# A change to a kernel

A Trainium2 kernel in raw Bass. Each change is traced through the code before it is run; then its result is given, and at the end why.

## The inputs

From the reference program:

~~~python
kernel_name = 'mk_adaln_d2_jaxref_r8_9ad184'
~~~

The reference program's inputs, by name, type and shape:

~~~text
L0_attn_x: float32 [8, 512, 128]
L0_ffn_shared_w1: float32 [512, 128]
L0_ffn_shared_b1: float32 [512]
L0_ffn_shared_w2: float32 [128, 512]
L0_ffn_shared_b2: float32 [128]
L0_ffn_router_w: float32 [8, 128]
L0_ffn_router_b: float32 [8]
L0_ffn_spec_w1: float32 [8, 512, 128]
L0_ffn_spec_b1: float32 [8, 512]
L0_ffn_spec_w2: float32 [8, 128, 512]
L0_ffn_spec_b2: float32 [8, 128]
L0_c: float32 [8, 128]
L0_wmod: float32 [128, 768]
L1_attn_W_qkv: float32 [16, 128, 24]
L1_attn_W_out: float32 [16, 8, 128]
L1_ffn_wf: float32 [128, 128]
L1_ffn_uf: float32 [128, 128]
L1_ffn_bf: float32 [128]
L1_ffn_wi: float32 [128, 128]
L1_ffn_ui: float32 [128, 128]
L1_ffn_bi: float32 [128]
L1_ffn_wc: float32 [128, 128]
L1_ffn_uc: float32 [128, 128]
L1_ffn_bc: float32 [128]
L1_ffn_wo: float32 [128, 128]
L1_ffn_uo: float32 [128, 128]
L1_ffn_bo: float32 [128]
L1_ffn_in_c: float32 [128]
L1_c: float32 [8, 128]
L1_wmod: float32 [128, 768]
~~~

## The kernel

This version passes the check below. Parts that the changes do not touch are left out, as marked.

~~~python
from contextlib import ExitStack
import numpy as np
import concourse.bass as bass
from concourse import mybir
F32 = mybir.dt.float32
F32R = mybir.dt.float32r
BF16 = mybir.dt.bfloat16
ALU = mybir.AluOpType
ACT = mybir.ActivationFunctionType
AX_X = mybir.AxisListType.X
P = 128
NB = 8
S = 512
D = 128
NT = S // P
NE = 9
NR = NE - 1
FF = 512
NC = FF // P
NU = NE * NC
VCH = (3,)
LAG = 3
RING = 6
NH = 16
HD = D // NH
LN_EPS = 1e-5
SIM_EPS = 1e-8
TINY = 1e-37
BIG = 1e30
NPART = 3
KROWS = NPART * NPART * HD
KMAX = KROWS + NPART
VW = 32
FG = 4
MAX_UNITS = [(0, (0, 1, 2, 3)), (1, (0, 1)), (1, (2, 3))] + [(t, (n,)) for t in (2, 3) for n in range(4)]
NM = NH // 4 * len(MAX_UNITS)
UNITS = [u for n in (0, 2) for u in (((n, 0, 0),), ((n, 1, 0), (n, 3, 3 * P)), ((n + 1, 0, 0),),
                                     ((n + 1, 1, 0), (n + 1, 3, 3 * P)), ((n, 2, 0), (n + 1, 2, 2 * P)))]
# ... lines 39 to 46 stand in the diff
A_TH, A_HT, A_COMB, A_RBC, A_EXP, A_OT = 5, 7, 10, 13, 19, 25
P_RSTD1, P_NORM, P_RSTD2 = 1, 8, 28
Y_AT = 8
def wait_low(eng, s, b, i):
    e, c = divmod(i, NC)
    mine = [j for j in range(NC) if (j in VCH) == (c in VCH)]
    eng.wait_ge(s["glv" if c in VCH else "gl"], NE * len(mine) * b + len(mine) * e + mine.index(c) + 1)
class Chain:
    def __init__(self, eng, sem, per, start=0):
        self.eng, self.sem, self.per, self.start = eng, sem, per, start
        self.base, self.n = start, 0
    def batch(self, b):
        assert self.n in (0, self.per), (self.n, self.per)
        self.base, self.n = self.start + b * self.per, 0
    def did(self, ins):
        ins.then_inc(self.sem, 1)
        self.n += 1
    def wait(self):
        self.eng.wait_ge(self.sem, self.base + self.n)
def layer0(nc, ins, X, modT, dram, out, stop):
    modrow_d, comb_d = dram("modrow_d", [NB, 4 * D]), dram("comb_d", [NR, S])
    with ExitStack() as ctx:
        def sb(name, shape, dt=F32):
            return ctx.enter_context(nc.sbuf_tensor(name, shape, dt))
        def sem(name):
            return ctx.enter_context(nc.semaphore("a_" + name))
        ident, ones, rank = sb("ident", [P, P]), sb("ones", [P, P]), sb("rank", [P, NR])
        w1h, w1l = sb("w1h", [P, NE, FF], F32R), sb("w1l", [P, NE, FF], F32R)
        w2h, w2l = sb("w2h", [P, NE, NC, D], F32R), sb("w2l", [P, NE, NC, D], F32R)
        b1, b2 = sb("b1", [P, NE, NC]), sb("b2", [P, NE])
        rw, rb = sb("rw", [P, NR]), sb("rb", [P, NR])
        cT, silu = sb("cT", [P, 2, NB]), sb("silu", [P, 2, NB])
        wmod = sb("wmod", [P, 2, 6, D])
        gmag = sb("gmag", [P, 2, NB])
        modrow, rmag = sb("modrow", [NB, 4, D]), sb("rmag", [NB, 2, D])
        BC = sb("BC", [P, NB, 4, D])
        half, eps, tiny = sb("half", [P, NT]), sb("eps", [P, NT]), sb("tiny", [P, NT])
        xs, x1 = sb("xs", [P, NT, D]), sb("x1", [P, NT, D])
        stats, mv, rstd = sb("stats", [P, NT, 6]), sb("mv", [P, NT, 2]), sb("rstd", [P, NT])
        n_tok, h_tok = sb("n_tok", [P, NT, D]), sb("h_tok", [P, NT, D])
        hT, rbc, oT = sb("hT", [P, S]), sb("rbc", [P, S]), sb("oT", [P, S])
        z_tok = oT[:, :].rearrange("p (t d) -> p t d", t=NT)
        n2, rn = sb("n2", [P, NT]), sb("rn", [P, NT])
        diag = sb("diag", [P, NT, P])
        R = sb("R", [P, NT, S])
        esum, rsum = sb("esum", [P, NT]), sb("rsum", [P, NT])
        h2T = sb("h2T", [P, S])
        h2h, h2l = sb("h2h", [P, S], F32R), sb("h2l", [P, S], F32R)
        L, Lb, key = sb("L", [P, NT, NR]), sb("Lb", [P, NT, NR]), sb("key", [P, NT, NR])
        sel1, sel2, comb = sb("sel1", [P, NT, NR]), sb("sel2", [P, NT, NR]), sb("comb", [P, NT, NR])
# ... lines 97 to 104 left out
        PS = ctx.enter_context(nc.psum_tensor("PS", [P, 8, 512], F32))
        AUX = PS[:, 0, :]
        def dots_bank(j):
            return PS[:, 1 + j % 2, :]
        def g_bank(i):
            return PS[:, 3 + i % 3, :]
        def y_bank(e):
            return PS[:, 6 + e % 2, :]
# ... lines 113 to 123 left out
        def _(sp):
# ... lines 125 to 143 left out
            def share_weights(b):
# ... lines 145 to 147 left out
                if isinstance(b, int) and b == 0:
# ... lines 149 to 166 left out
        def _(pool):
# ... lines 168 to 208 left out
            def pair(b, after=True):
                for i in range(NU):
                    low_part(b, i)
                    if after:
# ... lines 213 to 226 left out
        def _(act):
            act.wait_ge(s["early"], EARLY)
            act.activation(silu[:, :, :], cT[:, :, :], ACT.Tanh, scale=0.5).then_inc(s["tanhc"], 1)
            def copy_hT(b):
                act.wait_ge(s["hT_ps"], b + 1)
                act.copy(hT[:, :], AUX).then_inc(s["hT"], 1)
# ... lines 233 to 235 left out
            def copy_norms(b):
                act.wait_ge(s["rbc_ps"], b + 1)
                act.copy(rbc[:, :], AUX).then_inc(s["rbc"], 1)
# ... lines 239 to 242 left out
            def copy_oT(b):
                act.wait_ge(s["oT_ps"], b + 1)
                act.copy(oT[:, :], AUX).then_inc(s["oT"], 1)
# ... lines 246 to 248 left out
            def copy_combT(b):
                act.wait_ge(s["combT_ps"], b + 1)
                act.copy(combT[:, :], PS[0:NR, 1, :]).then_inc(s["combT"], 1)
            def gelu(b, i):
                e, c = divmod(i, NC)
                act.wait_ge(s["mm1"], NU * b + i + 1)
                if not (isinstance(b, int) and b == 0 and i < RING):
# ... lines 256 to 258 left out
            for e in range(NE):
                act.wait_ge(s[f"staged{e % 2}"], 32 * (e // 2) + 32)
                act.copy(w1h[:, e, :], stage[:, e % 2, 0, :]).then_inc(s["whi"], 1)
                act.copy(w2h[:, e, :, :].rearrange("p c d -> p (c d)"), stage[:, e % 2, 1, :]).then_inc(s["whi"], 1)
# ... lines 263 to 270 left out
            def pair(b, after=True):
                for i in range(NU):
# ... lines 273 to 277 left out
                    if after:
# ... lines 279 to 291 left out
        def _(pe):
            pe.wait_ge(s["early"], EARLY)
            pe.wait_ge(s["silu"], 1)
            for bank, k0, k1 in ((1, 0, 4), (2, 4, 6)):
                pe.matmul(PS[0:NB, bank, 0:(k1 - k0) * D], silu[:, 0, :],
                          wmod[:, 0, k0:k1, :].rearrange("p k d -> p (k d)"), start=True, stop=True)
            for l in range(2):
                for k in range(6):
                    i = pe.matmul(PS[:, 3, (l * 6 + k) * NB:(l * 6 + k + 1) * NB], wmod[:, l, k, :], silu[:, l, :],
                                  start=True, stop=True)
            i.then_inc(s["modps"], 1)
            def transposes(src, ready, bank=0):
                for t in range(NT):
                    i = pe.transpose(PS[:, bank, t * P:(t + 1) * P], src[:, t, :], ident[:, :])
# ... lines 306 to 309 left out
            def dots(b, j):
# ... lines 311 to 313 left out
                if j == 0 and not (isinstance(b, int) and b == 0):
                    pe.wait_ge(s["combT"], b)
                pe.matmul(dots_bank(j), hT[:, j * P:(j + 1) * P], hT[:, :], start=True, stop=True).then_inc(s["dots"], 1)
            def share_norms(b):
                pe.wait_ge(s["diag"], b + 1)
                pe.wait_ge(s["hT"], b + 1)
                for t in range(NT):
                    i = pe.matmul(PS[:, 0, t * P:(t + 1) * P], ones[:, :], diag[:, t, :], start=True, stop=True)
# ... lines 322 to 333 left out
            def router(b):
                pe.wait_ge(s["h2T"], b + 1)
                for t in range(NT):
                    i = pe.matmul(PS[:, 1, t * NR:(t + 1) * NR], h2T[:, t * P:(t + 1) * P], rw[:, :],
                                  start=True, stop=True)
                i.then_inc(s["logit_ps"], 1)
            def transpose_comb(b):
                pe.wait_ge(s["comb"], b + 1)
                for t in range(NT):
                    i = pe.transpose(PS[0:NR, 1, t * P:(t + 1) * P], comb[:, t, :], ident[:, :])
# ... lines 344 to 347 left out
            def first_product(b, i):
                e, c = divmod(i, NC)
                if i == 0:
                    pe.wait_ge(s["split"], b + 1)
                if isinstance(b, int) and b == 0 and c == 0:
                    pe.wait_ge(s["wlo"], e + 1)
                if not (isinstance(b, int) and b == 0 and i < 3):
# ... lines 355 to 359 left out
            def second_product(b, i):
                e, c = divmod(i, NC)
                wait_low(pe, s, b, i)
                if c == 0 and not (isinstance(b, int) and b == 0 and e < 2):
# ... lines 364 to 378 left out
            def pair(b, before=True, after=True):
                for i in range(NU):
# ... lines 381 to 387 left out
                    if before and i == T_Z:
                        transpose_z(b - 1)
                    if after:
# ... lines 391 to 394 left out
                        if T_DOTS <= i < T_DOTS + NT:
                            if before and i == T_DOTS + 1:
# ... lines 397 to 408 left out
            pair(0, before=False)
            with pe.Fori(1, NB - 1) as b:
                pair(b)
            pair(NB - 1, after=False)
            transpose_z(NB - 1)
        @block.vector
        def _(dve):
# ... lines 416 to 418 left out
            first.did(dve.scalar_tensor_tensor(out=silu[:, :, :], in0=silu[:, :, :], scalar=1.0, in1=cT[:, :, :],
                                               op0=ALU.add, op1=ALU.mult))
            first.wait()
            dve.tensor_scalar(silu[:, :, :], silu[:, :, :], 0.5, None, ALU.mult).then_inc(s["silu"], 1)
            dve.wait_ge(s["modps"], 1)
            def gate(dst, src, mag):
                first.did(dve.tensor_scalar(dst, src, 0.0, 2.0, ALU.is_ge, ALU.mult))
                first.wait()
                first.did(dve.scalar_tensor_tensor(out=mag, in0=dst, scalar=-1.0, in1=src, op0=ALU.add, op1=ALU.mult))
# ... lines 428 to 430 left out
                return dve.scalar_tensor_tensor(out=dst, in0=dst, scalar=-1.0, in1=mag, op0=ALU.add, op1=ALU.mult)
            ps_row = PS[0:NB, 1:3, :].rearrange("p a (k d) -> p (a k) d", d=D)
# ... lines 433 to 436 left out
            ps_T = PS[:, 3, 0:12 * NB].rearrange("p (l k b) -> p l k b", l=2, k=6)
# ... lines 438 to 456 left out
            def normalize(src, nth, b):
                dve.wait_ge(s["rstd"], 2 * b + nth)
                dve.wait_ge(s["stat"], 2 * b + nth)
                for t in range(NT):
                    i = dve.tensor_scalar(n_tok[:, t, :], src[:, t, :], mv[:, t, 0:1], rstd[:, t:t + 1],
                                          ALU.subtract, ALU.mult)
# ... lines 463 to 467 left out
            def tokens(b):
                ch.did(normalize(xs, 1, b))
                ch.wait()
                ch.did(dve.tensor_tensor(h_tok[:, :, :], n_tok[:, :, :], rows(1, b), ALU.mult))
                ch.wait()
                dve.tensor_tensor(h_tok[:, :, :], h_tok[:, :, :], rows(0, b), ALU.add).then_inc(s["htok"], 1)
            def norm_diagonals(b):
                dve.wait_ge(s["rn"], b + 1)
                for t in range(NT):
                    i = dve.tensor_scalar(diag[:, t, :], ident[:, :], rn[:, t:t + 1], None, ALU.mult)
                i.then_inc(s["diag"], 1)
            def products_of_norms(b):
                dve.wait_ge(s["rbc"], b + 1)
                for j in range(NT):
                    i = dve.tensor_scalar(R[:, j, :], rbc[:, :], rn[:, j:j + 1], 1.0 / SIM_EPS, ALU.mult, ALU.min)
                i.then_inc(s["R"], 1)
            def similarities(b, j):
                dve.wait_ge(s["dots"], NT * b + j + 1)
                dve.wait_ge(s["R"], b + 1)
                dve.tensor_tensor(R[:, j, :], dots_bank(j), R[:, j, :], ALU.mult).then_inc(s["sim"], 1)
            def attention_out(b):
# ... lines 489 to 492 left out
                for t in range(NT):
                    i = dve.scalar_tensor_tensor(out=n_tok[:, t, :], in0=PS[:, 0, t * P:(t + 1) * P],
                                                 scalar=rsum[:, t:t + 1], in1=h_tok[:, t, :], op0=ALU.mult, op1=ALU.add)
                ch.did(i)
                ch.wait()
                ch.did(dve.tensor_tensor(n_tok[:, :, :], n_tok[:, :, :], rows(2, b), ALU.mult))
# ... lines 499 to 502 left out
                ch.did(dve.tensor_scalar(X[:, b, :, :], x1[:, :, :], 1.0, None, ALU.mult))
            def second_tokens(b):
                normalize(x1, 2, b).then_inc(s["n2tok"], 1)
            def second_modulation(b):
                dve.wait_ge(s["h2_ps"], b + 1)
                dve.tensor_scalar(h2T[:, :], AUX, modT[:, 0, 4, bass.ds(b, 1)], modT[:, 0, 3, bass.ds(b, 1)], ALU.mult,
                                  ALU.add).then_inc(s["h2T"], 1)
            def split_h2(b):
                dve.wait_ge(s["h2T"], b + 1)
                if not (isinstance(b, int) and b == 0):
# ... lines 513 to 520 left out
            def first_largest(sel, src, top):
# ... lines 522 to 526 left out
                mo.did(dve.tensor_tensor(key[:, :, :], key[:, :, :], ranks, ALU.mult))
# ... lines 528 to 531 left out
            def route_first(b):
                mo.batch(b)
                dve.wait_ge(s["logit_ps"], b + 1)
                mo.did(dve.tensor_tensor(L[:, :, :], PS[:, 1, 0:NT * NR].rearrange("p (t e) -> p t e", t=NT),
                                         rb[:, :].unsqueeze(1).broadcast_to([P, NT, NR]), ALU.add))
                first_largest(sel1, L, m1)
            def route_second(b):
                mo.wait()
                mo.did(dve.scalar_tensor_tensor(out=Lb[:, :, :], in0=sel1[:, :, :], scalar=-BIG, in1=L[:, :, :],
                                                op0=ALU.mult, op1=ALU.add))
# ... lines 542 to 544 left out
            def route_weights(b):
                dve.wait_ge(s["th"], b + 1)
                dve.tensor_scalar(w1st[:, :], th[:, :], 0.5, 0.5, ALU.mult, ALU.add)
                mo.did(dve.tensor_scalar(w2nd[:, :], th[:, :], -0.5, 0.5, ALU.mult, ALU.add))
                mo.wait()
                mo.did(dve.tensor_tensor(sel1[:, :, :], sel1[:, :, :], each(w1st), ALU.mult))
                mo.did(dve.tensor_tensor(sel2[:, :, :], sel2[:, :, :], each(w2nd), ALU.mult))
                mo.wait()
                dve.tensor_tensor(comb[:, :, :], sel1[:, :, :], sel2[:, :, :], ALU.add).then_inc(s["comb"], 1)
            def high_part(b, i):
                dve.wait_ge(s["g"], NU * b + i + 1)
                if not (isinstance(b, int) and b == 0 and i < RING):
# ... lines 557 to 562 left out
            def expert_out(b, e):
                dve.wait_ge(s["mm2"], NU * b + NC * (e + 1))
                if e == 0:
                    if not (isinstance(b, int) and b == 0):
# ... lines 567 to 572 left out
                dve.scalar_tensor_tensor(out=tmp[:, e % 2, :], in0=y_bank(e), scalar=b2[:, e:e + 1],
                                         in1=WB[:, e - 1, :], op0=ALU.add, op1=ALU.mult).then_inc(s["y_used"], 1)
            def finish(b):
                dve.wait_ge(s["z_ps"], b + 1)
                dve.tensor_tensor(z_tok[:, :, :], PS[:, 2, :].rearrange("p (t d) -> p t d", t=NT), rows(3, b),
                                  ALU.mult).then_inc(s["z_used"], 1)
# ... lines 579 to 592 left out
            def pair(b, before=True, after=True):
                for i in range(NU):
# ... lines 595 to 601 left out
                    if before and i == V_Z:
                        finish(b - 1)
                    if after:
# ... lines 605 to 624 left out
                if after:
                    split_h2(b + 1)
                expert_out(b, NE - 1)
            pair(0, before=False)
            with dve.Fori(1, NB - 1) as b:
                pair(b)
            pair(NB - 1, after=False)
            finish(NB - 1)
def layer1(nc, ins, out, X, modT, dram, stop):
    q_d, k_d = dram("q_d", [NPART, HD, NH, S], BF16), dram("k_d", [NPART, NPART, HD, NH, S], BF16)
    mx_d, o_d = dram("mx_d", [NPART, NH * S], BF16), dram("o_d", [2, P, S])
    with ExitStack() as ctx:
        def sb(name, shape, dt=F32):
            return ctx.enter_context(nc.sbuf_tensor(name, shape, dt))
        def sem(name):
            return ctx.enter_context(nc.semaphore("b_" + name))
# ... lines 641 to 643 left out
        wq, wout = sb("wq", [P, 3, D]), sb("wout", [P, D])
# ... lines 645 to 649 left out
        h3 = sb("h3", [P, S])
        qf, kf, left = sb("qf", [P, S]), sb("kf", [P, S]), sb("left", [P, S])
        q3, k3 = sb("q3", [P, NPART, S], BF16), sb("k3", [P, NPART, S], BF16)
        QST, KST = sb("QST", [KMAX, 2, NH, S], BF16), sb("KST", [KMAX, 2, NH, S], BF16)
        VA = sb("VA", [P, 2, NT, NH, VW])
        nm = sb("nm", [P, 2, NH, NT])
        nmT, nleft = sb("nmT", [NH * NT, P]), sb("nleft", [NH * NT, P])
        nm3 = sb("nm3", [NH * NT, NPART, P], BF16)
        W = sb("W", [P, 2, UG, S])
        OT = sb("OT", [P, 2, S])
        Z, rz, zT = sb("Z", [P, HD + 1, S // HD]), sb("rz", [P, S // HD]), sb("zT", [P, S])
        stat4, mv4, rstd4 = sb("stat4", [P, NT, 6]), sb("mv4", [P, NT, 2]), sb("rstd4", [P, NT])
        n4 = sb("n4", [P, NT, D])
        h4 = sb("h4", [P, S])
        gates, cst = sb("gates", [P, 3, S]), sb("cst", [P, S])
        keep, new = sb("keep", [P, S]), sb("new", [P, S])
        XO, cu = sb("XO", [P, NB, S]), sb("cu", [P, S])
        PS = ctx.enter_context(nc.psum_tensor("PB", [P, 8, S], F32))
        B0, B1, B2 = PS[:, 0, :], PS[:, 1, :], PS[:, 2, :]
        OUT = (6, 7)
        names = ("loads wsum const eyes zero onesrow st3 rs3 n3 h3_ps h3 q_ps qf k_ps kf q3 k3 qd kd qst v_ps va sc mx nm_ps"
                 " nmT nm3 mxd mxs sT w pv po od z zT x3_ps x3 st4 rs4 n4 h4_ps h4 g_ps gate xo c cu_ps cu pre th hg"
                 " f_ps fin store pool_b dve_p dve_f dve_m dve_t").split()
        s = {n: sem(n) for n in names}
        block = ctx.enter_context(nc.Block())
        loads = [(eye[:, :], ins["ident"]), (wout[:, :], ins["wout"]),
                 (wq[:, :, :], ins["wq"]), (maskf[:, :, :], ins["mask"]), (gw[:, :, :], ins["gw"]),
                 (gbias[:, :], ins["gbias"])]
        LOADS = 16 * len(loads)
        def bodies(eng, body):
            body(0, 0, False, True)
            with eng.Fori(0, (NB - 2) // 2) as r:
                for k in range(2):
                    body(2 * r + k + 1, (k + 1) % 2, True, True)
            body(NB - 1, (NB - 1) % 2, True, False)
        @block.sync
        def _(sp):
            for dst, src in loads:
                sp.dma_start(dst, src).then_inc(s["loads"], 16)
            sp.wait_ge(s["const"], 1)
            for par in range(2):
                sp.dma_start(KST[KROWS:KMAX, par, :, :],
                             ones16[:, :].unsqueeze(1).broadcast_to([NPART, NH, S])).then_inc(s["onesrow"], 16)
            def stack(b, par):
                sp.wait_ge(s["q3"], b + 1)
                sp.dma_start(q_d.rearrange("s h n q -> (h n) s q"), q3[:, :, :]).then_inc(s["qd"], 16)
                sp.wait_ge(s["k3"], b + 1)
                for sq in range(NPART):
                    sp.dma_start(k_d[:, sq].rearrange("s h n q -> (h n) s q"), k3[:, :, :]).then_inc(s["kd"], 16)
                sp.wait_ge(s["qd"], 16 * b + 16)
                for sk in range(NPART):
                    sp.dma_start(QST[sk * NPART * HD:(sk + 1) * NPART * HD, par, :, :].rearrange("p n q -> p (n q)"),
                                 q_d.rearrange("s h n q -> (s h) (n q)")).then_inc(s["qst"], 16)
                sp.wait_ge(s["kd"], 48 * b + 48)
                sp.dma_start(KST[0:KROWS, par, :, :].rearrange("p n q -> p (n q)"),
                             k_d.rearrange("k s h n q -> (k s h) (n q)")).then_inc(s["qst"], 16)
            def share_maxima(b, par):
                sp.wait_ge(s["nm3"], b + 1)
# ... lines 708 to 720 stand in the diff
            share_maxima(0, 0)
# ... lines 722 to 729 stand in the diff
                    sp.wait_ge(s["fin"], FG * r + k + 1)
                    sp.dma_start(out[FG * r + k].rearrange("(t p) d -> p t d", p=P),
                                 X[:, FG * r + k, :, :]).then_inc(s["store"], 16)
            sp.wait_ge(s["store"], 16 * NB)
        @block.gpsimd
        def _(pool):
            pool.memset(half[:, :], -0.5)
            pool.memset(eps[:, :], LN_EPS)
            pool.memset(one[:, :], 1.0)
            pool.memset(nm[:, :, :, :], 0.0)
            pool.memset(ones16[:, :], 1.0).then_inc(s["const"], 1)
            pool.memset(VA[:, :, :, :, :], 0.0).then_inc(s["zero"], 1)
            pool.wait_ge(s["zero"], 1)
            for j in range(4):
                c = (j % 3) * (HD + 1) + HD
                i = pool.memset(VA[:, :, :, 4 * j:4 * j + 4, c:c + 1].rearrange("p a k n o -> p (a k) (n o)"), 1.0)
            i.then_inc(s["zero"], 1)
            ch = Chain(pool, s["pool_b"], 1)
            ch4 = Chain(pool, s["dve_p"], 1)
            def inverse_root(ch, dst, src, ready):
                ch.did(pool.tensor_tensor(dst, src, eps[:, :], ALU.add))
                ch.wait()
                pool.tensor_tensor(dst, dst, half[:, :], ALU.pow).then_inc(ready, 1)
            def rstd_third(b):
                ch.batch(b)
                pool.wait_ge(s["st3"], b + 1)
                inverse_root(ch, rstd3[:, :], mv3[:, :, 1], s["rs3"])
            def rstd_fourth(b):
                ch4.batch(b)
                pool.wait_ge(s["st4"], b + 1)
                inverse_root(ch4, rstd4[:, :], mv4[:, :, 1], s["rs4"])
            pool.wait_ge(s["const"], 1)
            rstd_third(0)
            def body(b, par, before, after):
                if after:
                    rstd_third(b + 1)
                if before:
                    rstd_fourth(b - 1)
            bodies(pool, body)
            rstd_fourth(NB - 1)
        @block.scalar
        def _(act):
            act.wait_ge(s["loads"], LOADS)
            def copy_q(b):
                act.wait_ge(s["q_ps"], b + 1)
# ... lines 775 to 791 stand in the diff
                    act.activation(gates[:, k, :], PS[:, k, :], ACT.Tanh, bias=gbh[:, k:k + 1] if k < 2 else gbias[:, 2:3],
                                   scale=0.5 if k < 2 else 1.0).then_inc(s["gate"], 1)
                act.wait_ge(s["g_ps"], 4 * b + 4)
                act.activation(XO[:, b, :] if isinstance(b, int) else XO[:, b, :], B0, ACT.Identity,
                               bias=gbias[:, 3:4]).then_inc(s["xo"], 1)
            copy_q(0)
            copy_k(0)
            def body(b, par, before, after):
                for v in range(NV):
                    exps(b, v)
                    if after and v == B_Q:
                        copy_q(b + 1)
                    if after and v == B_K:
# ... lines 805 to 811 stand in the diff
            act.copy(cu[:, :], PS[:, 4, :]).then_inc(s["cu"], 1)
            with act.Fori(0, NB // FG) as r:
                for k in range(FG):
                    act.wait_ge(s["pre"], FG * r + k + 1)
                    act.activation(W[:, 0, k, :], W[:, 0, k, :], ACT.Tanh).then_inc(s["th"], 1)
        @block.tensor
        def _(pe):
            pe.wait_ge(s["loads"], LOADS)
            pe.wait_ge(s["const"], 1)
            pe.matmul(PS[:, 0, 0:1], wout[:, :], one[:, :], start=True, stop=True).then_inc(s["wsum"], 1)
            def tiles(v):
                return v[:, :].rearrange("p (t q) -> p t q", t=NT)
            def transposes(bank, src, ready):
                for t in range(NT):
                    i = pe.transpose(bank[:, t * P:(t + 1) * P], src[:, t, :], eye[:, :])
                i.then_inc(ready, 1)
            def transpose_third(b):
                pe.wait_ge(s["n3"], b + 1)
                transposes(B0, n3, s["h3_ps"])
            def project_q(b):
# ... lines 832 to 843 stand in the diff
                if u == 0:
                    pe.wait_ge(s["qst"], 64 * b + 64)
                if u >= 2:
                    pe.wait_ge(s["mx"], NM * b + u - 1)
                cols = (t + 1) * P
                for i, n in enumerate(heads):
                    n += 4 * g4
                    c0 = i * cols
                    bank = PS[:, 1 + u % 2, :]
                    pe.matmul(bank[:, c0:c0 + cols], QST[0:KROWS, par, n, t * P:(t + 1) * P], KST[0:KROWS, par, n, 0:cols],
                              start=True, stop=False)
                    last = pe.matmul(bank[:, c0 + t * P:c0 + cols], eye16[:, :], mask16[:, :], start=False, stop=True)
                last.then_inc(s["sc"], 1)
            def transpose_maxima(b):
                pe.wait_ge(s["mx"], NM * b + NM)
                pe.transpose(PS[:, 0, 0:P], nm[:, :, :, :].rearrange("p a n t -> p (a n t)"), eye[:, :]).then_inc(s["nm_ps"], 1)
            def scores(b, par, v):
                if v == 0:
                    pe.wait_ge(s["mxs"], 16 * b + 16)
                    if not (isinstance(b, int) and b == 0):
                        pe.wait_ge(s["w"], NV * b)
                elif v >= 3:
                    pe.wait_ge(s["w"], NV * b + v - 2)
                for n, k, c0 in UNITS[v % UG]:
                    n += 4 * (v // UG)
                    bank, cols = PS[:, 3 + v % 3, :], (NT - k) * P
                    pe.matmul(bank[:, c0:c0 + cols], KST[:, par, n, k * P:(k + 1) * P], QST[:, par, n, k * P:S],
                              start=True, stop=False)
                    last = pe.matmul(bank[:, c0:c0 + P], eye16[:, :], maskT16[:, :], start=False, stop=True)
                last.then_inc(s["sT"], 1)
# ... lines 874 to 880 stand in the diff
                    for quad in range(4):
                        u, c0 = WHERE[quad, k]
                        last = pe.matmul(PS[32 * quad:32 * quad + 32, OUT[j // 3], k * P:S], VA[:, par, k, 4 * j + quad, :],
                                         W[:, j % 2, u, c0:c0 + (NT - k) * P], start=(k == 0 and j in (0, 3)),
# ... lines 885 to 890 stand in the diff
                pe.wait_ge(s["n4"], b + 1)
                transposes(B2, n4, s["h4_ps"])
            def gate_sums(b, k):
                if k == 0:
                    pe.wait_ge(s["h4"], b + 1)
                    pe.wait_ge(s["c"], b + 1)
                if k == 3:
                    pe.wait_ge(s["gate"], 3 * b + 1)
                    pe.matmul(B0, gw[:, 6, :], h4[:, :], start=True, stop=True).then_inc(s["g_ps"], 1)
                    return
                pe.matmul(PS[:, k, :], gw[:, 2 * k, :], h4[:, :], start=True, stop=False)
                pe.matmul(PS[:, k, :], gw[:, 2 * k + 1, :], cst[:, :], start=False, stop=True).then_inc(s["g_ps"], 1)
            pe.wait_ge(s["eyes"], 1)
            transpose_third(0)
            project_q(0)
            project_k(0)
            project_v(0)
            pe.wait_ge(s["onesrow"], 32)
            pe.wait_ge(s["va"], 1)
            for u in range(NM):
                row_scores(0, 0, u)
            transpose_maxima(0)
            def body(b, par, before, after):
                for v in range(NV):
                    scores(b, par, v)
                    if v >= UG and (v - C_LAG) % UG == UG - 1:
# ... lines 917 to 933 stand in the diff
                                if before and u == 0:
                                    pe.wait_ge(s["gate"], 3 * b)
                                if u == 0:
                                    pe.wait_ge(s["va"], b + 2)
                                row_scores(b + 1, 1 - par, u)
                if after:
                    if before:
                        pe.wait_ge(s["xo"], b)
                    transpose_maxima(b + 1)
                values(b, par, 3)
            bodies(pe, body)
            transpose_out(NB - 1)
            transpose_fourth(NB - 1)
            for k in range(4):
                gate_sums(NB - 1, k)
            pe.wait_ge(s["c"], NB + 1)
            pe.matmul(PS[:, 4, :], gw[:, 7, :], cst[:, :], start=True, stop=True).then_inc(s["cu_ps"], 1)
            with pe.Fori(0, NB // FG) as r:
                for k in range(FG):
                    pe.wait_ge(s["hg"], FG * r + k + 1)
                    transposes(PS[:, k, :], W[:, 0, k, :].rearrange("p (t q) -> p t q", t=NT), s["f_ps"])
        @block.vector
        def _(dve):
            dve.wait_ge(s["loads"], LOADS)
            dve.tensor_copy(eye16[:, :], eye[:, :])
            dve.tensor_copy(mask16[:, :], maskf[:, 0, :])
            dve.tensor_copy(maskT16[:, :], maskf[:, 1, :])
            dve.tensor_scalar(gbh[:, :], gbias[:, 0:2], 0.5, None, ALU.mult).then_inc(s["eyes"], 1)
            dve.memset(cst[:, :], 0.0)
            dve.wait_ge(s["wsum"], 1)
            dve.tensor_copy(wsum[:, :], PS[:, 0, 0:1])
            dve.drain()
            dve.tensor_scalar(yscale[:, :], modT[:, 1, 2, :], wsum[:, 0:1], None, ALU.mult)
            dve.tensor_scalar(cst[:, :], cst[:, :], gbias[:, 4:5], None, ALU.add).then_inc(s["c"], 1)
            fr, mx = Chain(dve, s["dve_f"], 6), Chain(dve, s["dve_m"], 3)
            rec = Chain(dve, s["dve_t"], 3)
            def statistics(b, stats, mv, ready):
                for t in range(NT):
                    dve.bn_stats(stats[:, t, :], X[:, b, t, :])
                dve.drain()
                for t in range(NT):
                    i = dve.bn_aggr(mv[:, t, :], stats[:, t, :])
                i.then_inc(ready, 1)
            def normalize(b, dst, mv, rstd, ready):
                for t in range(NT):
                    i = dve.tensor_scalar(dst[:, t, :], X[:, b, t, :], mv[:, t, 0:1], rstd[:, t:t + 1],
                                          ALU.subtract, ALU.mult)
                i.then_inc(ready, 1)
            def split(ch, parts, src, left, ready):
                ch.did(dve.tensor_copy(parts[:, 0, :], src))
                ch.wait()
                ch.did(dve.tensor_tensor(left, src, parts[:, 0, :], ALU.subtract))
                ch.wait()
                ch.did(dve.tensor_copy(parts[:, 1, :], left))
                ch.wait()
                dve.tensor_tensor(parts[:, 2, :], left, parts[:, 1, :], ALU.subtract).then_inc(ready, 1)
            def normalize_third(b):
                dve.wait_ge(s["rs3"], b + 1)
                dve.wait_ge(s["st3"], b + 1)
                normalize(b, n3, mv3, rstd3, s["n3"])
            def modulate(b, dst, bank, k, come, ready):
                dve.wait_ge(come, b + 1)
                dve.tensor_scalar(dst[:, :], bank, modT[:, 1, k + 1, bass.ds(b, 1)], modT[:, 1, k, bass.ds(b, 1)],
                                  ALU.mult, ALU.add).then_inc(ready, 1)
            def split_q(b):
                fr.batch(b)
                dve.wait_ge(s["qf"], b + 1)
                split(fr, q3, qf[:, :], left[:, :], s["q3"])
            def split_k(b):
                dve.wait_ge(s["kf"], b + 1)
                dve.wait_ge(s["q3"], b + 1)
# ... lines 1005 to 1011 stand in the diff
                i.then_inc(s["va"], 1)
            def maxima(b, u):
                g4, (t, heads) = u // len(MAX_UNITS), MAX_UNITS[u % len(MAX_UNITS)]
                dve.wait_ge(s["sc"], NM * b + u + 1)
                n0, k, cols = 4 * g4 + heads[0], len(heads), (t + 1) * P
                dve.tensor_reduce(nm[:, 0, n0:n0 + k, t], PS[:, 1 + u % 2, 0:k * cols].rearrange("p (k q) -> p k q", k=k),
                                  AX_X, ALU.max, negate=True).then_inc(s["mx"], 1)
            def split_maxima(b):
                dve.wait_ge(s["nm_ps"], b + 1)
                dve.tensor_copy(nmT[:, :], PS[0:NH * NT, 0, 0:P]).then_inc(s["nmT"], 1)
# ... lines 1022 to 1027 stand in the diff
                dve.drain()
                dve.scalar_tensor_tensor(out=zT[:, :].rearrange("p (r h) -> p h r", h=HD), in0=Z[:, 0:HD, :],
                                         scalar=yscale[:, bass.ds(b, 1)],
                                         in1=rz[:, :].unsqueeze(1).broadcast_to([P, HD, S // HD]),
                                         op0=ALU.mult, op1=ALU.mult).then_inc(s["zT"], 1)
            def add_attention(b):
                dve.wait_ge(s["x3_ps"], b + 1)
                dve.tensor_tensor(X[:, b, :, :], X[:, b, :, :], B1.rearrange("p (t d) -> p t d", t=NT),
                                  ALU.add).then_inc(s["x3"], 1)
                dve.drain()
                statistics(b, stat4, mv4, s["st4"])
            def normalize_fourth(b):
                dve.wait_ge(s["rs4"], b + 1)
                dve.wait_ge(s["st4"], b + 1)
                normalize(b, n4, mv4, rstd4, s["n4"])
            def recur(b):
                rec.batch(b)
                dve.wait_ge(s["gate"], 3 * b + 3)
                dve.wait_ge(s["g_ps"], 4 * b + 3)
                rec.did(dve.scalar_tensor_tensor(out=keep[:, :], in0=gates[:, 0, :], scalar=1.0, in1=cst[:, :], op0=ALU.add, op1=ALU.mult))
                rec.did(dve.scalar_tensor_tensor(out=new[:, :], in0=gates[:, 1, :], scalar=1.0, in1=gates[:, 2, :], op0=ALU.add, op1=ALU.mult))
                rec.wait()
                rec.did(dve.tensor_tensor(keep[:, :], keep[:, :], new[:, :], ALU.add))
                rec.wait()
                dve.tensor_scalar(cst[:, :], keep[:, :], 0.5, None, ALU.mult).then_inc(s["c"], 1)
            statistics(0, stat3, mv3, s["st3"])
            normalize_third(0)
            modulate(0, h3, B0, 0, s["h3_ps"], s["h3"])
            split_q(0)
            split_k(0)
            dve.wait_ge(s["zero"], 2)
            place_values(0, 0)
            for u in range(NM):
                maxima(0, u)
            split_maxima(0)
# ... lines 1063 to 1095 stand in the diff
            normalize_fourth(NB - 1)
            modulate(NB - 1, h4, B2, 3, s["h4_ps"], s["h4"])
            recur(NB - 1)
            dve.wait_ge(s["cu"], 1)
            dve.wait_ge(s["xo"], NB)
            with dve.Fori(0, NB // FG) as r:
                for k in range(FG):
                    b = FG * r + k
                    dve.tensor_tensor(W[:, 0, k, :], XO[:, b, :], cu[:, :], ALU.add).then_inc(s["pre"], 1)
                for k in range(FG):
                    b = FG * r + k
                    dve.wait_ge(s["th"], b + 1)
                    dve.tensor_scalar(W[:, 0, k, :], W[:, 0, k, :], modT[:, 1, 5, bass.ds(b, 1)], None,
                                      ALU.mult).then_inc(s["hg"], 1)
                for k in range(FG):
                    b = FG * r + k
                    dve.wait_ge(s["f_ps"], b + 1)
                    dve.tensor_tensor(X[:, b, :, :], X[:, b, :, :], PS[:, k, :].rearrange("p (t d) -> p t d", t=NT),
                                      ALU.add).then_inc(s["fin"], 1)
def build(nc, ins, out, stop=None):
    with ExitStack() as ctx:
        X = ctx.enter_context(nc.sbuf_tensor("X", [P, NB, NT, D], F32))
        modT = ctx.enter_context(nc.sbuf_tensor("modT", [P, 2, 6, NB], F32))
        def dram(name, shape, dt=F32):
            return nc.dram_tensor(name, shape, dt, kind="Internal").ap()
        layer0(nc, ins, X, modT, dram, out, stop)
        if stop != "A":
            layer1(nc, ins, out, X, modT, dram, stop)
def host_layout(v):
    a = {k: np.asarray(x) for k, x in v.items()}
    w1 = np.concatenate([a["L0_ffn_shared_w1"][None], a["L0_ffn_spec_w1"]])
    w2 = np.concatenate([a["L0_ffn_shared_w2"][None], a["L0_ffn_spec_w2"]])
    b1 = np.concatenate([a["L0_ffn_shared_b1"][None], a["L0_ffn_spec_b1"]])
    b2 = np.concatenate([a["L0_ffn_shared_b2"][None], a["L0_ffn_spec_b2"]])
    wqkv = a["L1_attn_W_qkv"].reshape(NH, D, 3, HD)
    return {
        "x": a["L0_attn_x"],
        "cT": np.stack([a["L0_c"].T, a["L1_c"].T], 1),
        "wmod": np.stack([a["L0_wmod"], a["L1_wmod"]], 1).reshape(D, 2, 6, D),
        "w1": w1.transpose(2, 0, 1),
        "w2": w2.reshape(NE, D, NC, P).transpose(3, 0, 2, 1),
        "b1": b1.reshape(NE, NC, P).transpose(2, 0, 1),
        "b2": b2.T,
        "rw": a["L0_ffn_router_w"].T,
        "rb": a["L0_ffn_router_b"][None],
        "wq": np.stack([wqkv[:, :, 0].transpose(1, 2, 0).reshape(D, NH * HD), wqkv[:, :, 1].transpose(1, 2, 0).reshape(D, NH * HD),
                        wqkv[:, :, 2].transpose(1, 0, 2).reshape(D, NH * HD)], 1),
        "wout": a["L1_attn_W_out"].reshape(NH * HD, D),
        "gw": np.stack([a["L1_ffn_" + n].T for n in ("wf", "uf", "wi", "ui", "wc", "uc", "wo", "uo")], 1),
# ... lines 1145 to 1163 left out
~~~

## The check

Each version is built for the chip and then run in the instruction-level simulator with its race detector on. The run must end, and the outputs must be finite and agree with the reference within bounds. A version can fail by a data race, a semaphore race, a deadlock, NaN or inf, wrong values, a read of memory that it has not written, or a refusal by the build. The simulator fills memory that was never written with NaN and refuses most reads of bytes that still belong to an earlier tile.

## Change 1, to the kernel above

~~~diff
--- before.py
+++ after.py
@@ -39,8 +39,8 @@
 WHERE = {(n, k): (u, c) for u, pieces in enumerate(UNITS) for n, k, c in pieces}
 UG = len(UNITS)
 NV = NH // 4 * UG
-C_LAG, C_H3, C_X3, C_Q, C_V, C_H4, C_G, C_MAX = 2, 1, 4, 5, 7, 11, (13, 14, 15, 17), 17
-B_Q, B_K, B_GATES, D_REC = 5, 6, 15, 4
+C_LAG, C_H3, C_Q, C_V, C_X3, C_H4, C_G0, C_G1, C_G2, C_G3, C_MAX = 2, 1, 3, 6, 9, 13, 15, 16, 17, 19, 17
+B_Q, B_K, B_GATES, D_REC, D_OUT = 4, 5, 15, 2, 40
 T_ROUTER, T_H, T_Z, T_COMB, T_NORM, T_DOTS, T_ATT, T_O, T_N = 0, 6, 5, 9, 12, 13, 21, 26, 31
 V_START, V_ROUTE1, V_TOK, V_ROUTE2, V_ROUTE3, V_Z, V_DIAG, V_R, V_SIM, V_OUT, V_TOK2, V_MOD = (
     0, 1, 4, 3, 7, 6, 10, 14, 15, 26, 29, 32)
@@ -708,13 +708,12 @@
                 sp.dma_start(mx_d.rearrange("s (k q) -> k s q", q=P), nm3[:, :, :]).then_inc(s["mxd"], 16)
                 sp.wait_ge(s["mxd"], 16 * b + 16)
                 sp.dma_start(QST[KROWS:KMAX, par, :, :].rearrange("p n q -> p (n q)"), mx_d).then_inc(s["mxs"], 16)
-            def reshape_out(b):
-                sp.wait_ge(s["po"], b + 1)
-                sp.dma_start(o_d.rearrange("a p q -> p a q"), OT[:, :, :]).then_inc(s["od"], 16)
-                sp.wait_ge(s["od"], 16 * b + 16)
-                for n in range(NH):
-                    j, quad = divmod(n, 4)
-                    bank, row = (0, 32 * quad + j * (HD + 1)) if j < 3 else (1, 32 * quad)
+            def reshape_out(b, bank):
+                sp.wait_ge(s["po"], 2 * b + bank + 1)
+                sp.dma_start(o_d[bank], OT[:, bank, :]).then_inc(s["od"], 16)
+                sp.wait_ge(s["od"], 32 * b + 16 * bank + 16)
+                for n in (range(0, 12), range(12, NH))[bank]:
+                    row = 32 * (n % 4) + (n // 4 % 3) * (HD + 1)
                     sp.dma_start(Z[n * HD:(n + 1) * HD, :, :],
                                  o_d[bank, row:row + HD + 1, :].rearrange("c (a r) -> a c r", a=HD)).then_inc(s["z"], 16)
             stack(0, 0)
@@ -722,8 +721,10 @@
             def body(b, par, before, after):
                 if after:
                     stack(b + 1, 1 - par)
+                reshape_out(b, 0)
+                if after:
                     share_maxima(b + 1, 1 - par)
-                reshape_out(b)
+                reshape_out(b, 1)
             bodies(sp, body)
             with sp.Fori(0, NB // FG) as r:
                 for k in range(FG):
@@ -775,17 +776,13 @@
                 act.activation(qf[:, :], B2, ACT.Copy, scale=float(HD) ** -0.5).then_inc(s["qf"], 1)
             def copy_k(b):
                 act.wait_ge(s["k_ps"], b + 1)
-                act.copy(kf[:, :], B0).then_inc(s["kf"], 1)
+                act.copy(kf[:, :], B1).then_inc(s["kf"], 1)
             def exps(b, v):
                 j = v // UG
                 act.wait_ge(s["sT"], NV * b + v + 1)
                 if v % UG == 0 and not (isinstance(b, int) and b == 0 and j < 2):
                     act.wait_ge(s["pv"], 4 * b + j - 1)
                 act.activation(W[:, j % 2, v % UG, :], PS[:, 3 + v % 3, :], ACT.Exp).then_inc(s["w"], 1)
-            def copy_out(b):
-                act.wait_ge(s["pv"], 4 * b + 4)
-                act.copy(OT[:, 0, :], PS[:, OUT[0], :])
-                act.copy(OT[:, 1, :], PS[:, OUT[1], :]).then_inc(s["po"], 1)
             def gates_of(b):
                 for k in range(3):
                     act.wait_ge(s["g_ps"], 4 * b + k + 1)
@@ -805,7 +802,6 @@
                         copy_k(b + 1)
                     if before and v == B_GATES:
                         gates_of(b - 1)
-                copy_out(b)
             bodies(act, body)
             gates_of(NB - 1)
             act.wait_ge(s["cu_ps"], 1)
@@ -832,12 +828,10 @@
                 pe.wait_ge(s["h3"], b + 1)
                 pe.matmul(B2, wq[:, 0, :], h3[:, :], start=True, stop=True).then_inc(s["q_ps"], 1)
             def project_k(b):
-                pe.matmul(B0, wq[:, 1, :], h3[:, :], start=True, stop=True).then_inc(s["k_ps"], 1)
+                pe.matmul(B1, wq[:, 1, :], h3[:, :], start=True, stop=True).then_inc(s["k_ps"], 1)
             def project_v(b):
-                if not (isinstance(b, int) and b < 2):
-                    pe.wait_ge(s["x3"], b - 1)
-                for t in range(NT):
-                    i = pe.matmul(B1[:, t * P:(t + 1) * P], h3[:, t * P:(t + 1) * P], wq[:, 2, :], start=True, stop=True)
+                for t in range(NT):
+                    i = pe.matmul(B0[:, t * P:(t + 1) * P], h3[:, t * P:(t + 1) * P], wq[:, 2, :], start=True, stop=True)
                 i.then_inc(s["v_ps"], 1)
             def row_scores(b, par, u):
                 g4, (t, heads) = u // len(MAX_UNITS), MAX_UNITS[u % len(MAX_UNITS)]
@@ -874,7 +868,7 @@
             def values(b, par, j):
                 pe.wait_ge(s["w"], NV * b + UG * (j + 1))
                 if j in (0, 3) and not (isinstance(b, int) and b == 0):
-                    pe.wait_ge(s["po"], b)
+                    pe.wait_ge(s["po"], 2 * b - 1 + j // 3)
                 if j == 0:
                     pe.wait_ge(s["va"], b + 1)
                 for k in range(NT):
@@ -885,6 +879,7 @@
                                          stop=(k == NT - 1 and j >= 2))
                 last.then_inc(s["pv"], 1)
             def transpose_out(b):
+                pe.wait_ge(s["kf"], b + 3) if not (isinstance(b, int) and b >= NB - 2) else None
                 pe.wait_ge(s["zT"], b + 1)
                 transposes(B1, tiles(zT), s["x3_ps"])
             def transpose_fourth(b):
@@ -917,17 +912,17 @@
                         values(b, par, (v - C_LAG) // UG)
                     if after and v == C_H3:
                         transpose_third(b + 1)
-                    if before and v == C_X3:
-                        transpose_out(b - 1)
                     if after and v == C_Q:
                         project_q(b + 1)
                         project_k(b + 1)
                     if after and v == C_V:
                         project_v(b + 1)
+                    if before and v == C_X3:
+                        transpose_out(b - 1)
                     if before and v == C_H4:
                         transpose_fourth(b - 1)
-                    if before and v in C_G:
-                        gate_sums(b - 1, C_G.index(v))
+                    if before and v in (C_G0, C_G1, C_G2, C_G3):
+                        gate_sums(b - 1, (C_G0, C_G1, C_G2, C_G3).index(v))
                     if after:
                         for u in range(NM):
                             if v == C_MAX + u // 2:
@@ -1005,7 +1000,7 @@
                 split(fr, k3, kf[:, :], left[:, :], s["k3"])
             def place_values(b, par):
                 dve.wait_ge(s["v_ps"], b + 1)
-                v_ps = B1.rearrange("p (k n h) -> p k n h", k=NT, h=HD)
+                v_ps = B0.rearrange("p (k n h) -> p k n h", k=NT, h=HD)
                 for j in range(4):
                     c = (j % 3) * (HD + 1)
                     i = dve.tensor_copy(VA[:, par, :, 4 * j:4 * j + 4, c:c + HD], v_ps[:, :, 4 * j:4 * j + 4, :])
@@ -1022,6 +1017,9 @@
                 mx.batch(b)
                 dve.wait_ge(s["nmT"], b + 1)
                 split(mx, nm3, nmT[:, :], nleft[:, :], s["nm3"])
+            def copy_out(b, bank):
+                dve.wait_ge(s["pv"], 4 * b + 3 + bank)
+                dve.tensor_scalar(OT[:, bank, :], PS[:, OUT[bank], :], 1.0, None, ALU.mult).then_inc(s["po"], 1)
             def scale_out(b):
                 dve.wait_ge(s["z"], 16 * NH * b + 16 * NH)
                 dve.reciprocal(rz[:, :], Z[:, HD, :])
@@ -1063,33 +1061,28 @@
             def body(b, par, before, after):
                 if after:
                     statistics(b + 1, stat3, mv3, s["st3"])
-                if before and not after:
-                    scale_out(b - 1)
-                if after:
                     normalize_third(b + 1)
-                if before and after:
-                    scale_out(b - 1)
-                if after:
                     modulate(b + 1, h3, B0, 0, s["h3_ps"], s["h3"])
-                if before:
-                    add_attention(b - 1)
-                if after:
                     split_q(b + 1)
                     split_k(b + 1)
-                if before:
-                    normalize_fourth(b - 1)
-                if after:
                     place_values(b + 1, 1 - par)
                 if before:
+                    scale_out(b - 1)
+                    add_attention(b - 1)
+                    normalize_fourth(b - 1)
                     modulate(b - 1, h4, B2, 3, s["h4_ps"], s["h4"])
                 if after:
                     for u in range(NM):
                         maxima(b + 1, u)
                         if before and u == D_REC:
                             recur(b - 1)
+                        if u == D_OUT:
+                            copy_out(b, 0)
                     split_maxima(b + 1)
-                elif before:
+                else:
                     recur(b - 1)
+                    copy_out(b, 0)
+                copy_out(b, 1)
             bodies(dve, body)
             scale_out(NB - 1)
             add_attention(NB - 1)
~~~

### Trace

1. Hunks in order.
 - Constants: PE positions become C_Q=3, C_V=6, C_X3=9, C_H4=13, C_G0..C_G3=15,16,17,19. C_H3=1 and C_MAX=17 stay. Act positions are B_Q=4, B_K=5, B_GATES=15. DVE gets D_REC=2 and D_OUT=40.
 - SP `reshape_out(b, bank)`: touches OT, o_d, Z; `po` counts 2 per batch, `od` 32, `z` 16*16.
 - SP body: bank 0 before `share_maxima`, bank 1 after.
 - Act: `copy_k` reads B1; `copy_out` is removed.
 - PE: `project_k` writes B1, `project_v` writes B0 with its `x3` wait dropped; `values` waits `po` at 2b-1+j//3; `transpose_out` gains a `kf` wait; the body is reordered.
 - DVE: `place_values` reads B0; `copy_out(b, bank)` is added; the body is reordered.

2. Constants. UNITS has 5 entries for each of n=0 and n=2, so UG=10 and NV=40. MAX_UNITS has 3+8=11 entries, so NM=44. The last row unit, u=43, falls at v=17+21=38, inside 40. D_OUT=40 is below 44, so it is reached. `values` 0, 1, 2 fall at v=11, 21, 31, and `values` 3 after the loop.

3. Output copies. Does `copy_out(b,0)` at u=40 block PE? It waits `pv` 4b+3, raised at v=31, while `maxima(40)` needs `sc` from v=37. PE has already passed v=31. `row_scores` u=42 at v=38 waits `mx` for 41 units, which `maxima(40)` supplies before the copy. The copy is a PSUM-to-SBUF `tensor_scalar` on DVE, a legal operand pair, with fp32 output.
 `values` j=0 waits `po` 2b-1 (bank 6 of b-1 copied) and j=3 waits 2b (bank 7 copied). Both match the increment order bank 0, bank 1.

4. OT and Z. For b=1, `copy_out(1,0)` rewrites OT bank 0, which the DMA of b=0 read. `scale_out(0)` on DVE waits `z` for 256, and each Z load follows the `od` wait, so those reads are complete. `reshape_out(1,0)` writes Z after `po` reaches 3, which follows `scale_out(0)` on DVE. `od` waits are 16, 32, 48, ..., with each transfer waited for before the next, so no two are in flight together. Heads 0..11 use rows 32*(n%4)+(n//4)*9 and heads 12..15 use 32*(n%4), matching the old mapping.

5. Banks 0 to 2. `project_k(b+1)` goes to B1 after the `h3` wait in `project_q`; earlier DVE readers of B1, `maxima` and `add_attention`, precede `h3` in DVE order. `project_v` writes B0, whose prior reader is the `h3` modulation, also covered by that wait. `gate_sums` k=0 writes B0 after `h4`, which DVE raises after `place_values`. `transpose_out(b-1)` overwrites B1 after `kf` reaches b+2, the copy of k for b+1; the static last two calls have no newer k. In body 0, row unit 0 writes bank 1 after `va` 2, which follows DVE's `kf` wait in `split_k`. Row unit 1 writes bank 2 after it on PE, and DVE's `qf` wait in `split_q` also precedes `va`. These orders close.

6. VA reuse: `place_values(b+1, 1-par)` waits `v_ps`, issued on PE after `values(b-1, 1-par, 3)`. The Trainium skill states that matmuls complete in program order, so the old reads are finished.

7. Gates. Question: can Act and PE still advance together with k=3 moved to v=19 and B_GATES left at 15? The Act body runs `exps(b,v)` and then, at v=15, `gates_of(b-1)`. That function reads the three gates and then executes `act.wait_ge(s["g_ps"], 4 * b + 4)` before the XO activation, all inside the function. So `exps(b,16)` cannot start until the fourth `g_ps` increment for b-1.
 The PE body runs `scores(b, par, v)` first in each trip. For v>=3 it has `pe.wait_ge(s["w"], NV * b + v - 2)`.

8. Body b=1, the first with `before`, by hand. Act finishes exps 0..15, so `w` = 40+16 = 56, then enters `gates_of(0)`.
 - PE v=15: needs `w` 53, then `gate_sums(0,0)` gives `g_ps` 1.
 - PE v=16: needs 54, then k=1 gives `g_ps` 2.
 - PE v=17: needs 55, k=2 gives `g_ps` 3; row unit 0 waits `gate` 3, which Act supplies.
 - PE v=18: needs 56, which is met; row units 2 and 3 proceed with `mx`. `recur(0)` on DVE has its `gate` 3 and `g_ps` 3.
 - PE v=19: `scores` waits `w` >= 40+19-2 = 57.
 Act has given 56 and waits for `g_ps` 4, which only `gate_sums(0,3)` gives, at v=19 after `scores(1,par,19)`.

9. Can another path supply either value? `w` is incremented only by `exps`, in Act order, and `g_ps` only by `gate_sums`, in PE order. The waits stand in each engine's own instruction stream, and the Trainium skill allows TensorE only to pull weight loads ahead; matmuls stay in program order. The old positions had k=3 at v=17, where `scores` needs count 15 of the 16 available, so there was slack. At 18 it would need exactly 16; at 19 it needs 17. The cycle closes on every schedule.

10. Weighing. Banks, OT, Z, VA and the semaphore counts held in steps 3 to 6, and body 0 runs no gates, so nothing found is met earlier. The certain fault is the cycle between Act's `gates_of(0)` and PE's `scores(1, par, 19)` in the second body. The forecast is a hang, with the left-out lines not touching the deciding waits.

Verdict before the run: it deadlocks (chance of passing: 3 in 100).

### Result

The version deadlocked.

~~~text
DeadlockException: Deadlock detected!
simulate(): machine quiescent with 16 timeline(s) still parked — deadlock:
  Core 0: PE waits for ACT, ACT waits for PE.
  The program has branches, so an instruction said to be still to come may never run.
  Core 0: PE is stuck at I-5231 (Matmult, kernel.py:864): b_w (Sem190) is 56 and must be >= 57. ACT I-3873 (Activation, kernel.py:785) adds 1 on each pass of its loop, and ACT is stuck in that loop at I-7898; 119 more instructions would add to it.
  Core 0: ACT is stuck at I-7898 (FusedRegOps, just before kernel.py:792): b_g_ps (Sem203) is 3 and must be >= 4. PE I-5169 (Matmult, kernel.py:897) adds 1 on each pass of its loop, and PE is stuck i
~~~

## Trying a fix

Steps 7 to 9 found this. PE holds `b_w` at 56 below 57 in `scores` at v=19; ACT holds `b_g_ps` at 3 below 4 in `gates_of`. The fourth sum must be issued by v=18; the distinct-position `index` lookup makes 18, not 17, right. The message is cut.

~~~diff
--- before.py
+++ after.py
@@ -40,5 +40,5 @@
 UG = len(UNITS)
 NV = NH // 4 * UG
-C_LAG, C_H3, C_Q, C_V, C_X3, C_H4, C_G0, C_G1, C_G2, C_G3, C_MAX = 2, 1, 3, 6, 9, 13, 15, 16, 17, 19, 17
+C_LAG, C_H3, C_Q, C_V, C_X3, C_H4, C_G0, C_G1, C_G2, C_G3, C_MAX = 2, 1, 3, 6, 9, 13, 15, 16, 17, 18, 17
 B_Q, B_K, B_GATES, D_REC, D_OUT = 4, 5, 15, 2, 40
 T_ROUTER, T_H, T_Z, T_COMB, T_NORM, T_DOTS, T_ATT, T_O, T_N = 0, 6, 5, 9, 12, 13, 21, 26, 31
~~~

At v=18 `scores` needs `w` 40b+16, which ACT has given before `gates_of(b-1)`. The fourth sum then waits only for the first gate and frees ACT. It precedes row units 2 and 3, which use banks 1 and 2, and `transpose_maxima` still waits `xo` before bank 0 is reused. The margin is exactly zero but sufficient. The remaining risk is a race in the moved banks or output copies that the deadlock hid. Chance of passing: 88 in 100.

The patched version passed the check.

The pass confirms that issuing the fourth gate product at v=18 breaks the cycle, and that no other fault showed. It cures the fault and adds no wait; the patched version was not run on a chip. It gives up one trip of the change's delay of that product. "must be issued by v=18" holds only while `B_GATES` is 15: by the count, 16 would also free v=19, which was not run.

## Why change 1 failed

The deciding rule comes from the code: two engines that each run a fixed order of waits stop for good when each one's next wait needs a count that stands behind the other's. Before the change the fourth product came at v=17, where `scores` asked for one count fewer than Act had given, and that protected these lines. A chip would hang too, since nothing else raises either count.

The trace in hindsight. Step 8 decided it before the run, with the same engines, semaphores and counts as the report, and step 9 excluded other suppliers. The slack in step 9 recounts correctly: the score needs 15 of 16 at v=17, 16 at v=18 and 17 at v=19. The patched version sits at v=18, with no slack, and passed. It keeps the moved banks and the split output copies, which agrees with steps 3 to 6; the failing run alone stopped in body 1 and could not test the later bodies. Steps 8 and 9 rest on no left-out lines.

To carry over. When a producer's trip is moved in one engine's unrolled loop while the consumer's trip on another engine stays, count how far the consumer has signalled when it blocks and compare that with every wait the producer meets before its moved instruction.
